# A change to a kernel

A Trainium2 kernel in raw Bass. Each change is traced through the code before it is run; then its result is given, and at the end why.

## The inputs

From the reference program:

~~~python
kernel_name = 'mk_early_fusion_d1_tok_img256_r4_36b31c'
~~~

The reference program's inputs, by name, type and shape:

~~~text
x: float32 [64, 64, 64, 64]
txt: float32 [64, 128, 64]
L0_tok_ln_q_w: float32 [64]
L0_tok_ln_q_b: float32 [64]
L0_tok_Wq: float32 [64, 64]
L0_tok_ln_kv_w: float32 [64]
L0_tok_ln_kv_b: float32 [64]
L0_tok_Wkv: float32 [128, 64]
L0_tok_proj_w: float32 [64, 64]
L0_tok_proj_b: float32 [64]
L0_attn_gamma: float32 [64]
L0_attn_beta: float32 [64]
L0_attn_Wq: float32 [64, 256]
L0_attn_Wk: float32 [64, 256]
L0_attn_Wv: float32 [64, 256]
L0_attn_Wg: float32 [64, 256]
L0_attn_bg: float32 [256]
L0_attn_Wo: float32 [256, 64]
L0_attn_bo: float32 [64]
L0_ffn_route_id: int32 [64]
L0_ffn_Wi: float32 [128, 64]
L0_ffn_bi: float32 [128]
L0_ffn_Wr: float32 [2, 16, 128, 128]
L0_ffn_br: float32 [2, 16, 128]
L0_ffn_Ws: float32 [2, 1, 128, 128]
L0_ffn_bs: float32 [2, 1, 128]
L0_ffn_Wo: float32 [64, 128]
L0_ffn_bo: float32 [64]
~~~

## The kernel

This version passes the check below. Parts that the changes do not touch are left out, as marked.

~~~python
from contextlib import ExitStack
import numpy as np
import concourse.bass as bass
from concourse import mybir
ALU = mybir.AluOpType
ACT = mybir.ActivationFunctionType
AX = mybir.AxisListType.X
F32 = mybir.dt.float32
F16 = mybir.dt.float16
I32 = mybir.dt.int32
NEWTON = 3
ROOT_STEPS = 3 * NEWTON + 1
P = 128
EPS = 1e-5
def wait(eng, semaphore, value):
    if isinstance(value, int) and value <= 0:
        return
    eng.wait_ge(semaphore, value)
def spread(ap, axis, count):
    ap = ap.unsqueeze(axis)
# ... lines 21 to 36 stand in the diff
    def sb(self, name, shape, dtype=F32):
        return self.stack.enter_context(self.nc.sbuf_tensor(self.prefix + name, shape, dtype))
    def ps(self, name, shape, dtype=F32):
        return self.stack.enter_context(self.nc.psum_tensor(self.prefix + name, shape, dtype))
    def sem(self, name):
        return self.stack.enter_context(self.nc.semaphore(self.prefix + name))
def setup_weights(nc, m, w, k):
    with ExitStack() as stack:
        t = Memory(nc, stack)
        C = 64
        wkv = t.sb("wkv", [P, C])
        wv = t.sb("wv", [C, C])
        wq2 = t.sb("wq2", [C, 2, C])
        proj2 = t.sb("proj2", [C, 2, C])
        kvw_row = t.sb("kvw_row", [P, C])
        kvb_row = t.sb("kvb_row", [C, C])
        wkv_sum = t.sb("wkv_sum", [P, 1])
        wkv2 = t.sb("wkv2", [P, 2, C])
        wvb = t.sb("wvb", [C, C])
        vbias = t.sb("vbias", [C, 1])
        ones = t.sb("ones", [C, P])
        vbias_cols = t.sb("vbias_cols", [C, P])
        projT = t.sb("projT", [C, C])
        projb_row = t.sb("projb_row", [P, C])
        qkvg = t.sb("qkvg", [P, 4, 256])
        qkvg_s = t.sb("qkvg_s", [P, 1024])
        wr = t.sb("wr", [P, 32, P])
        ws = t.sb("ws", [P, 2, P])
        brs = t.sb("brs", [32, P])
        bss = t.sb("bss", [32, P])
        wi = t.sb("wi", [P, 2, C])
        wi_s = t.sb("wi_s", [P, P])
        wo_nat = t.sb("wo_nat", [C, P])
        bank = [t.ps(f"sbank{i}", [P, 512]) for i in range(2)]
        loaded, zeroed, made = t.sem("loaded"), t.sem("zeroed"), t.sem("made")
        vec, product, moved = t.sem("vec"), t.sem("product"), t.sem("moved")
        n_loads = [0]
        with nc.Block() as block:
            @block.sync
            def _(sp):
                def load(dst, src):
                    sp.dma_start(dst, src).then_inc(loaded, 16)
                    n_loads[0] += 16
                load(wkv[:], w["tok_Wkv"])
                load(wv[:], w["tok_Wkv"][C:2 * C, :])
                for d in range(2):
                    load(wq2[:, d, :], w["tok_Wq"])
                    load(proj2[:, d, :], w["tok_proj_w"])
                    load(k.lnq_w[d * C:(d + 1) * C, :], w["tok_ln_q_w"].unsqueeze(1))
                    load(k.lnq_b[d * C:(d + 1) * C, :], w["tok_ln_q_b"].unsqueeze(1))
                    for n, name in enumerate(("attn_Wq", "attn_Wk", "attn_Wv", "attn_Wg")):
                        load(qkvg[d * C:(d + 1) * C, n, :], w[name])
                    load(wi[:, d, :], w["ffn_Wi"])
                load(kvw_row[:], w["tok_ln_kv_w"].partition_broadcast(P))
# ... lines 91 to 108 left out
            def _(pool):
# ... lines 110 to 120 left out
            def _(dve):
                def step(instruction):
                    steps[0] += 1
                    instruction.then_inc(vec, 1)
                    dve.wait_ge(vec, steps[0])
                dve.wait_ge(loaded, n_loads[0])
                dve.wait_ge(made, 2)
                for img in range(2):
                    step(dve.memset(k.centre[64 * img:64 * img + 64, 64 * img:64 * img + 64], -1.0 / C))
                step(dve.tensor_tensor(k.centre[:], k.centre[:], k.ident[:], ALU.add))
                step(dve.tensor_reduce(k.parity[:], k.ident[:].rearrange("p (t a) -> p a t", a=2), AX, ALU.add))
                step(dve.tensor_tensor(wkv[:], wkv[:], kvw_row[:], ALU.mult))
                step(dve.tensor_reduce(wkv_sum[:], wkv[:], AX, ALU.add))
                step(dve.tensor_scalar(wkv_sum[:], wkv_sum[:], -1.0 / C, None, ALU.mult))
                for d in range(2):
                    step(dve.tensor_scalar(wkv2[:, d, :], wkv[:], wkv_sum[:, 0:1], None, ALU.add))
                step(dve.tensor_tensor(wvb[:], wv[:], kvb_row[:], ALU.mult))
                step(dve.tensor_reduce(vbias[:], wvb[:], AX, ALU.add))
                step(dve.tensor_scalar(vbias_cols[:], ones[:], vbias[:, 0:1], None, ALU.mult))
                step(dve.tensor_scalar(qkvg_s[:], qkvg[:].rearrange("p a b -> p (a b)"), 64.0, None, ALU.mult))
# ... lines 141 to 145 left out
                for hi, lo, whole in split:
                    step(dve.tensor_copy(hi, whole))
                    step(dve.tensor_tensor(lo, whole, hi, ALU.subtract))
                for n in range(2):
                    step(dve.tensor_tensor(ws[:, n, :], ws[:, n, :], k.ident[:], ALU.add))
                    for e in range(16):
                        step(dve.tensor_tensor(wr[:, 16 * n + e, :], wr[:, 16 * n + e, :], ws[:, n, :], ALU.add))
                step(dve.tensor_tensor(brs[:], brs[:], bss[:], ALU.add))
                def copy(n, dst, src, scale=1.0):
                    dve.wait_ge(product, n + 1)
                    dve.tensor_scalar(dst, src, scale, None, ALU.mult).then_inc(moved, 1)
                def halves(n, dst, src_of, scale=1.0):
                    dve.wait_ge(product, n + 1)
                    dve.tensor_scalar(dst[0:64, 0:64], src_of(0), scale, None, ALU.mult)
                    dve.tensor_scalar(dst[64:128, 64:128], src_of(1), scale, None, ALU.mult).then_inc(moved, 1)
# ... lines 161 to 170 left out
                for half in range(2):
                    last = dve.tensor_tensor(k.tok_const[:, 64 * half:64 * half + 64], bank[0][:, 0:64],
                                             projb_row[:], ALU.add)
                last.then_inc(moved, 1)
                dve.wait_ge(product, 6)
                dve.tensor_scalar(wi_s[:], bank[1][:, 0:128], 64.0, None, ALU.mult).then_inc(moved, 1)
                dve.wait_ge(moved, 6)
                step(dve.tensor_copy(k.wi_hi[:], wi_s[:]))
                step(dve.tensor_tensor(k.wi_lo[:], wi_s[:], k.wi_hi[:], ALU.subtract))
# ... lines 180 to 184 left out
            def _(pe):
# ... lines 186 to 205 left out
def local_attention(nc, x, k):
    PAIRS, RING = 32, 4
    ROOTING = ROOT_STEPS + 1
    with ExitStack() as stack:
# ... lines 210 to 213 left out
        squares, var = t.sb("squares", [P, 34, 2]), t.sb("var", [P, 68])
        mean_sq = t.sb("mean_sq", [P, 4, 64])
        root, half_sq = t.sb("root", [P, 68]), t.sb("half_sq", [P, 68])
        rstd = [t.sb(f"rstd{i}", [P, 34, 2]) for i in range(2)]
# ... lines 218 to 236 left out
        feat_part, feat_done, x_turned, squared = t.sem("feat_part"), t.sem("feat_done"), t.sem("x_turned"), t.sem("squared")
        feat_turned, feat_ready, feat_squared = t.sem("feat_turned"), t.sem("feat_ready"), t.sem("feat_squared")
        rooting, rstd_ready = t.sem("rooting"), t.sem("rstd_ready")
# ... lines 240 to 247 left out
        def over_pairs(eng, first, body, tail):
# ... lines 249 to 251 left out
            with eng.Fori(1, PAIRS // RING - 1) as g:
                for slot in range(RING):
                    body(g * RING + slot, slot)
            for slot in range(RING):
                body(PAIRS - RING + slot, slot)
            tail()
        def known(r, least, most):
            return not isinstance(r, int) or least <= r <= most
        with nc.Block() as block:
            @block.sync
            def _(sp):
                def load(r, slot):
                    if known(r, RING, PAIRS):
# ... lines 265 to 276 left out
            def _(pool):
                def features(r, slot, half):
# ... lines 279 to 282 left out
                    pool.tensor_tensor(f1[:], xp[:, 0, :], xp[:, 1, :], ALU.add).then_inc(feat_part, 1)
                    for i in (2, 3):
                        pool.wait_ge(feat_part, 4 * u + i - 1)
                        pool.tensor_tensor(f1[:], f1[:], xp[:, i, :], ALU.add).then_inc(feat_part, 1)
                    pool.wait_ge(feat_part, 4 * u + 3)
                    f = f1[:].rearrange("p (t j) -> p t j", j=4)
                    pool.tensor_tensor(f2[:], f[:, :, 0:2], f[:, :, 2:4], ALU.add).then_inc(feat_part, 1)
                    pool.wait_ge(feat_part, 4 * u + 4)
                    wait(pool, feat_turned, r - 1)
                    pool.tensor_tensor(feat_ch[slot % 2][:, half, :], f2[:, :, 0], f2[:, :, 1], ALU.add).then_inc(feat_done, 1)
                def sum_pixels(u, par):
                    wait(pool, wv_done, 4 * u + 4)
                    w = wv[par]
                    for n, half in enumerate((8, 4, 2)):
                        pool.tensor_tensor(w[:, 0:half], w[:, 0:half], w[:, half:2 * half], ALU.add).then_inc(agg_part, 1)
                        pool.wait_ge(agg_part, 3 * u + n + 1)
                    wait(pool, agg_n_ready, u - 1)
                    pool.tensor_tensor(agg[par][:], w[:, 0], w[:, 1], ALU.add).then_inc(agg_ready, 1)
                def first():
                    for r in range(2):
                        for half in range(2):
                            features(r, r, half)
                def body(r, slot):
                    more = known(r, 0, PAIRS - 3)
                    if more:
                        features(r + 2, (slot + 2) % RING, 0)
                    if known(r, 1, PAIRS):
                        sum_pixels(2 * r - 1, 1)
                    if more:
                        features(r + 2, (slot + 2) % RING, 1)
                    sum_pixels(2 * r, 0)
                over_pairs(pool, first, body, lambda: sum_pixels(2 * PAIRS - 1, 1))
            @block.scalar
            def _(act):
                def copy(dst, src, after, count, done, scale=1.0):
                    act.wait_ge(after, count)
                    act.activation(dst, src, ACT.Copy, scale=scale).then_inc(done, 1)
                def square_pixels(r, half, i):
                    step = 8 * r + 4 * half + i
                    act.wait_ge(x_turned, step + 1)
                    if half == 0 and i == 0:
                        wait(act, rooting, ROOTING * (r - 1) + 1)
                    for j in range(4):
                        for img in range(2):
                            group = 16 * half + 4 * i + j
                            act.activation(x_bank[i % 2][:, j, img], x_bank[i % 2][:, j, img], ACT.Square,
                                           accum_out=squares[:, group, img:img + 1]).then_inc(squared, 1)
                def patch_means(r, slot):
                    wait(act, feat_c_ready, r - 1)
                    copy(feat[slot % 2][:], q_bank[:, 0:256], feat_turned, r + 1, feat_ready, 1.0 / 16)
                    wait(act, feat_squared, 4 * r)
                    for n in range(4):
                        act.activation(mean_sq[:, n], q_bank[:, 256 + 64 * n:320 + 64 * n], ACT.Square, scale=1.0 / 16,
                                       accum_out=squares[:, 32 + n // 2, n % 2:n % 2 + 1]).then_inc(feat_squared, 1)
                def affine_means(r):
                    act.wait_ge(q_turned, r + 1)
                    act.activation(q_hatT[:], q_bank[:, 0:256], ACT.Identity, bias=k.lnq_b[:, 0:1],
                                   scale=k.lnq_w[:, 0:1]).then_inc(q_hatT_ready, 1)
                def move_queries(r, slot):
                    wait(act, kq_done, 8 * (r - 2) + 8)
                    copy(q[slot % 2][:].rearrange("p a b -> p (a b)"), q_bank[:, 256:512], q_mm, r + 1, q_ready)
                def exponential(u, par):
                    act.wait_ge(shifted, u + 1)
                    act.activation(expo[par][:], logit[par][:], ACT.Exp).then_inc(exp_ready, 1)
                def turned(u):
                    copy(aggT[:], a_bank[:, 0:128], agg_turned, u + 1, aggT_ready)
                def first():
                    for half in range(2):
# ... lines 351 to 375 stand in the diff
                    turned(2 * PAIRS - 1)
                over_pairs(act, first, body, tail)
            @block.tensor
            def _(pe):
                def turn_pixels(r, slot, half, i):
                    step = 8 * r + 4 * half + i
                    if half == 0 and i == 0:
                        loaded(pe, r, slot)
                    wait(pe, squared, 8 * step - 8)
                    pixels = x_pair[slot][:, i, 512 * half:512 * half + 512].rearrange("p (t j) -> p j t", j=4)
                    for j in range(4):
                        last = pe.matmul(x_bank[i % 2][:, j].rearrange("p m c -> p (m c)"), pixels[:, j, :], k.centre[:],
                                         start=True, stop=True)
                    last.then_inc(x_turned, 1)
                def prepare_a(r, slot):
                    pe.wait_ge(feat_done, 2 * r + 2)
                    wait(pe, q_ready, r)
                    for half in range(2):
                        pe.transpose(q_bank[:, P * half:P * half + P], feat_ch[slot % 2][:, half, :], k.ident[:])
                    for half in range(2):
                        last = pe.matmul(q_bank[:, 256 + P * half:256 + P * half + P], feat_ch[slot % 2][:, half, :],
                                         k.centre[:], start=True, stop=True)
                    last.then_inc(feat_turned, 1)
                def prepare_b(r, slot):
                    pe.wait_ge(q_hat_ready, r + 1)
                    for half in range(2):
                        last = pe.transpose(q_bank[:, P * half:P * half + P],
                                            q_hat[:, P * half:P * half + P], k.ident[:])
                    last.then_inc(q_turned, 1)
                def queries(r, slot):
                    pe.wait_ge(q_hatT_ready, r + 1)
                    for half in range(2):
                        last = pe.matmul(q_bank[:, 256 + P * half:256 + P * half + P], q_hatT[:, P * half:P * half + P],
                                         k.w_q[:], start=True, stop=True)
                    last.then_inc(q_mm, 1)
                def project_pixels(u, slot, half, i, banks, weights, done, used):
                    wait(pe, used, 4 * u + i - 1)
                    pixels = x_pair[slot][:, i, 512 * half:512 * half + 512].rearrange("p (t j) -> p j t", j=4)
                    for j in range(4):
                        last = pe.matmul(banks[i % 2][:, j, :], pixels[:, j, :], weights[:], start=True, stop=True)
                    last.then_inc(done, 1)
                def keys(u, slot, half, i):
                    project_pixels(u, slot, half, i, k_bank, k.w_k, k_mm, kq_done)
                def values(u, slot, half, i):
                    project_pixels(u, slot, half, i, v_bank, k.w_v, v_mm, wv_done)
                def turn(u):
                    pe.wait_ge(agg_n_ready, u + 1)
                    wait(pe, h_ready, u)
                    pe.transpose(a_bank[:, 0:P], agg_n[:], k.ident[:]).then_inc(agg_turned, 1)
                def project(u):
                    pe.wait_ge(aggT_ready, u + 1)
                    pe.matmul(a_bank[:, P:2 * P], aggT[:], k.w_proj[:], start=True, stop=True).then_inc(proj_mm, 1)
                def first():
                    for half in range(2):
# ... lines 430 to 435 stand in the diff
                    for half in range(2):
# ... lines 437 to 448 stand in the diff
                        if before:
                            turn(u - 2)
                        if more and half == 0:
# ... lines 452 to 457 stand in the diff
                    for u in (2 * PAIRS - 2, 2 * PAIRS - 1):
                        turn(u)
                        project(u)
# ... lines 461 to 481 stand in the diff
                    dve.scalar_tensor_tensor(out=q_hat[:].rearrange(view, g=4), in0=q_bank[:, 256:512].rearrange(view, g=4),
                                             scalar=1.0 / 16, in1=spread(rstd[slot % 2][:, 32:34].rearrange("p g m -> p (g m)"), 2, 64),
                                             op0=ALU.mult, op1=ALU.mult).then_inc(q_hat_ready, 1)
                def residual(r, slot):
                    wait(dve, h_ready, 2 * (r - 2) + 2)
                    dve.wait_ge(feat_ready, r + 1)
                    dve.tensor_tensor(feat_c[slot % 2][:].rearrange("p (f m) -> p f m", f=2),
                                      feat[slot % 2][:].rearrange("p (f m) -> p f m", f=2),
                                      spread(k.tok_const[:], 1, 2), ALU.add).then_inc(feat_c_ready, 1)
                def score(u, r, slot, half, i):
                    dve.wait_ge(k_mm, 4 * u + i + 1)
                    dve.tensor_tensor(kq[:, 4 * i:4 * i + 4, :], k_bank[i % 2][:],
                                      spread(q[slot % 2][:, half, :], 1, 4), ALU.mult).then_inc(kq_done, 1)
                def sum_scores(u, half):
                    dve.wait_ge(kq_done, 4 * u + 4)
                    wait(dve, exp_ready, u - 1)
                    dve.tensor_reduce(logit[half][:], kq[:].rearrange("p n (h d) -> p (n h) d", d=8), AX, ALU.add).then_inc(logits_raw, 1)
                def shift(u, r, slot, par):
                    half = par
                    dve.wait_ge(logits_raw, u + 1)
                    dve.wait_ge(rstd_ready, r + 1)
                    rs = rstd[slot % 2][:, 16 * half:16 * half + 16].rearrange("p g m -> p (g m)")
                    dve.tensor_tensor(logit[par][:].rearrange("p (a h) -> p a h", h=8),
                                      logit[par][:].rearrange("p (a h) -> p a h", h=8),
                                      spread(rs, 2, 8), ALU.mult).then_inc(logits_ready, 1)
                    dve.wait_ge(logits_ready, u + 1)
                    dve.tensor_reduce(top[:], logit[par][:].rearrange("p (n g) -> p g n", g=16), AX, ALU.max).then_inc(top_ready, 1)
                    dve.wait_ge(top_ready, u + 1)
                    dve.tensor_tensor(logit[par][:].rearrange("p (n g) -> p n g", g=16),
                                      logit[par][:].rearrange("p (n g) -> p n g", g=16),
                                      spread(top[:], 1, 16), ALU.subtract).then_inc(shifted, 1)
                def weights(u, slot, half):
                    dve.wait_ge(exp_ready, u + 1)
                    wait(dve, wv_done, 4 * u)
                    rs = rstd[slot % 2][:, 16 * half:16 * half + 16].rearrange("p g m -> p (g m)")
                    dve.tensor_tensor(weight[:].rearrange("p (a h) -> p a h", h=8),
                                      expo[half][:].rearrange("p (a h) -> p a h", h=8),
                                      spread(rs, 2, 8), ALU.mult).then_inc(weight_ready, 1)
                    dve.tensor_reduce(denom[:], expo[half][:].rearrange("p (n g) -> p g n", g=16), AX, ALU.add).then_inc(denom_ready, 1)
                    dve.wait_ge(denom_ready, u + 1)
                    dve.reciprocal(inv[half][:], denom[:]).then_inc(inv_ready, 1)
                    dve.wait_ge(weight_ready, u + 1)
                    wait(dve, agg_ready, u - 1)
                def weigh(u, half, i):
                    dve.wait_ge(v_mm, 4 * u + i + 1)
                    dve.tensor_tensor(wv[half][:, 4 * i:4 * i + 4, :].rearrange("p n (h d) -> p (n h) d", d=8),
                                      v_bank[i % 2][:].rearrange("p n (h d) -> p (n h) d", d=8),
                                      spread(weight[:, 64 * i:64 * i + 64], 2, 8), ALU.mult).then_inc(wv_done, 1)
                def normalise(u, half):
                    dve.wait_ge(agg_ready, u + 1)
                    dve.wait_ge(inv_ready, u + 1)
                    wait(dve, agg_turned, u)
                    dve.tensor_tensor(agg_n[:].rearrange("p (g d) -> p g d", d=8),
                                      agg[half][:].rearrange("p (g d) -> p g d", d=8),
                                      spread(inv[half][:], 2, 8), ALU.mult).then_inc(agg_n_ready, 1)
                def finish(u, r, slot, half):
                    dve.wait_ge(proj_mm, u + 1)
                    dve.wait_ge(feat_c_ready, r + 1)
                    dve.tensor_tensor(k.h_tok[:, bass.ds(2 * r, 2), half, :],
                                      a_bank[:, P:2 * P].rearrange("p (m c) -> p m c", m=2),
# ... lines 542 to 547 stand in the diff
                    more, nxt, prev = known(r, 0, PAIRS - 2), (slot + 1) % RING, (slot - 1) % RING
                    before = known(r, 1, PAIRS)
                    for half in range(2):
                        u = 2 * r + half
                        if half or before:
                            weights(u - 1, slot if half else prev, 1 - half)
                        dve.wait_ge(q_ready, r + 1)
                        for i in range(4):
                            score(u, r, slot, half, i)
                            if half or before:
# ... lines 558 to 566 stand in the diff
                        if more and half:
                            residual(r + 1, nxt)
                def tail():
                    last = PAIRS - 1
                    weights(2 * last + 1, RING - 1, 1)
                    for i in range(4):
                        weigh(2 * last + 1, 1, i)
                    for half in range(2):
                        normalise(2 * last + half, half)
                        finish(2 * last + half, last, RING - 1, half)
                over_pairs(dve, first, body, tail)
def normalise_and_turn(nc, tokens, target_of, stores, var_scale, var_add, k, affine):
    ALL, GROUPS = 192, 24
    chunks, banks = ALL // GROUPS, GROUPS // 8
    with ExitStack() as stack:
        t = Memory(nc, stack, "attn_" if affine else "ffn_")
        stats = t.sb("stats", [P, ALL // 2, 2, 3])
        var, root, half_sq, rstd = (t.sb(n, [P, ALL]) for n in ("var", "root", "half_sq", "rstd"))
        normed = [t.sb(f"normed{i}", [P, GROUPS, 64]) for i in range(2)]
        split = [t.sb(f"split{i}", [P, GROUPS, 2, 64], F16) for i in range(2)]
        bank = [t.ps(f"turn{i}", [P, 8, P], F16) for i in range(2 * banks)]
        stored, measured, rooting, rstd_ready = t.sem("stored"), t.sem("measured"), t.sem("rooting"), t.sem("rstd_ready")
        centred, scaled, weighted, norm_ready = t.sem("centred"), t.sem("scaled"), t.sem("weighted"), t.sem("norm_ready")
        hi_ready, split_ready, turned, moved = t.sem("hi_ready"), t.sem("split_ready"), t.sem("turned"), t.sem("moved")
        def over_chunks(eng, body, tail=None):
            for c in range(2):
                body(c, c)
            with eng.Fori(1, chunks // 2) as g:
                for c in range(2):
                    body(2 * g + c, c)
            if tail:
                tail()
        def started(n):
            return not isinstance(n, int) or n >= 0
        with nc.Block() as block:
            @block.sync
            def _(sp):
                for dst, src in stores:
                    sp.dma_start(dst, src).then_inc(stored, 16)
                sp.wait_ge(stored, 16 * len(stores))
            @block.vector
            def _(dve):
                with dve.Fori(0, chunks) as c:
                    for i in range(GROUPS // 2):
                        dve.bn_stats(stats[:, bass.ds(c * (GROUPS // 2) + i, 1)].rearrange("p g m s -> p (g m s)"),
                                     tokens[:, bass.ds(c * GROUPS + 2 * i, 2), :].rearrange("p m c -> p c m")).then_inc(measured, 1)
                dve.wait_ge(measured, ALL // 2)
                count = [0]
                def step(instruction):
                    instruction.then_inc(rooting, 1)
                    count[0] += 1
# ... lines 618 to 625 stand in the diff
                    z = normed[par]
                    wait(dve, split_ready, n - 1)
                    dve.tensor_tensor(z[:], tokens[:, bass.ds(n * GROUPS, GROUPS), :],
                                      means[:, bass.ds(n * GROUPS, GROUPS), 1:2].to_broadcast([P, GROUPS, 64]),
                                      ALU.subtract).then_inc(centred, 1)
                    dve.wait_ge(centred, n + 1)
                    dve.tensor_tensor(z[:], z[:], rstd[:, bass.ds(n * GROUPS, GROUPS)].unsqueeze(2).to_broadcast([P, GROUPS, 64]),
                                      ALU.mult).then_inc(scaled if affine else norm_ready, 1)
                    if affine:
                        dve.wait_ge(scaled, n + 1)
                        dve.tensor_tensor(z[:], z[:], spread(k.gamma_row[:], 1, GROUPS), ALU.mult).then_inc(weighted, 1)
                def second_part(n, par):
                    dve.wait_ge(hi_ready, n + 1)
                    dve.tensor_tensor(split[par][:, :, 1, :], normed[par][:], split[par][:, :, 0, :],
                                      ALU.subtract).then_inc(split_ready, 1)
                def body(n, par):
                    normalise(n, par)
                    if started(n - 1):
                        second_part(n - 1, 1 - par)
                over_chunks(dve, body, lambda: second_part(chunks - 1, 1))
            if affine:
                @block.gpsimd
                def _(pool):
                    def body(n, par):
                        pool.wait_ge(weighted, n + 1)
                        pool.tensor_tensor(normed[par][:], normed[par][:], spread(k.beta_row[:], 1, GROUPS),
                                           ALU.add).then_inc(norm_ready, 1)
                    over_chunks(pool, body)
            @block.tensor
            def _(pe):
                def body(n, par):
                    pe.wait_ge(split_ready, n + 1)
                    for a in range(banks):
                        wait(pe, moved, banks * (n - 2) + a + 1)
                        for i in range(8):
                            last = pe.transpose(bank[par * banks + a][:, i, :],
                                                split[par][:, 8 * a + i].rearrange("p s c -> p (s c)"), k.ident16[:])
                        last.then_inc(turned, 1)
                over_chunks(pe, body)
            @block.scalar
            def _(act):
                def first_part(n, par):
                    act.wait_ge(norm_ready, n + 1)
                    wait(act, turned, banks * (n - 1))
                    act.activation(split[par][:, :, 0, :], normed[par][:], ACT.Copy).then_inc(hi_ready, 1)
                def move(n, par):
                    for a in range(banks):
                        act.wait_ge(turned, banks * n + a + 1)
                        act.activation(target_of(n, a), bank[par * banks + a][:], ACT.Copy).then_inc(moved, 1)
                def body(n, par):
                    first_part(n, par)
                    if started(n - 1):
                        move(n - 1, 1 - par)
                over_chunks(act, body, lambda: move(chunks - 1, 1))
def tied_scores(nc, zT, h_half, h_source, k):
    with ExitStack() as stack:
# ... lines 682 to 699 left out
        with nc.Block() as block:
            @block.sync
            def _(sp):
# ... lines 703 to 705 left out
            def _(pe):
# ... lines 707 to 736 left out
            def _(act):
# ... lines 738 to 743 left out
            def _(dve):
                for u in range(len(UNITS)):
                    for a in range(1, 16, 2):
                        move(dve, u, a, moved_v, lambda o, i: dve.tensor_scalar(o, i, 1.0 / 64, None, ALU.mult))
                dve.wait_ge(summed, len(UNITS))
                scale = 32 ** -0.5 * 384 ** -0.5
                for h in range(2):
                    last = dve.tensor_scalar(score[64 * h:64 * h + 64], s_bank[64 * h:64 * h + 64, :, h, :], scale, None, ALU.mult)
# ... lines 752 to 757 left out
                dve.tensor_reduce(denom[:], score[:], AX, ALU.add).then_inc(vec, 1)
# ... lines 759 to 761 left out
                for a in range(2):
                    last = dve.tensor_tensor(att2[:, :, :, a], score[:], spread(inv[:], 2, 64), ALU.mult)
                last.then_inc(vec, 1)
                for g in range(4):
                    dve.wait_ge(att_turned, g + 1)
                    for h in range(2):
                        last = dve.tensor_tensor(k.att_blocks[:, 2 * g + h].rearrange("p (s a) -> p s a", a=2),
                                                 spread(t_bank[g % 2][:, 64 * h:64 * h + 64], 2, 2),
                                                 spread(k.parity[:], 1, 64), ALU.mult)
                    last.then_inc(att_used, 1)
def tied_output(nc, zT, h_half, k):
    CH, CHUNKS, PEEL, LAG = 8, 24, 4, 3
    with ExitStack() as stack:
# ... lines 775 to 798 left out
        with nc.Block() as block:
            @block.gpsimd
            def _(pool):
                pool.tensor_tensor(h_half, h_half, spread(k.attn_bo_row[:], 1, 192), ALU.add).then_inc(biased, 1)
            @block.tensor
            def _(pe):
# ... lines 805 to 821 left out
                def turn(n, par, a):
# ... lines 823 to 838 left out
                def body(n, par):
                    for a in range(4):
# ... lines 841 to 846 left out
                        if inside(n - 2):
                            turn(n - 2, par, a)
# ... lines 849 to 852 left out
            def _(act):
# ... lines 854 to 875 left out
            def _(dve):
                def bias_gates(n, par, a):
                    dve.wait_ge(g_mm, 4 * n + a + 1)
                    wait(dve, gated_ready, 4 * (n - 2) + 4)
                    dve.scalar_tensor_tensor(out=gate[par][:, 2 * a:2 * a + 2], in0=g_bank[a % 2][:], scalar=1.0 / 64,
                                             in1=spread(k.bg_row[:], 1, 2), op0=ALU.mult, op1=ALU.add).then_inc(gate_raw, 1)
                def multiply(n, par, a):
# ... lines 883 to 886 left out
                    dve.tensor_tensor(gated[par][:, :, 64 * a:64 * a + 64].rearrange(view, h=2), o_bank[a % 2][:],
                                      gate[par][:, :, 64 * a:64 * a + 64].rearrange(view, h=2), ALU.mult).then_inc(gated_ready, 1)
                def add(n):
                    dve.wait_ge(out_mm, 4 * n + 4)
                    dve.wait_ge(biased, 1)
                    dve.tensor_tensor(h_half[:, bass.ds(n * CH, CH), :], h_half[:, bass.ds(n * CH, CH), :], r_bank[:],
                                      ALU.add).then_inc(added, 1)
                def body(n, par):
                    for a in range(4):
                        if inside(n):
                            bias_gates(n, par, a)
                        if a == 0 and inside(n - 3):
                            add(n - 3)
# ... lines 900 to 902 left out
def feed_forward(nc, zT, h_dram, out, k):
    B, L, RING = 64, 384, 4
    with ExitStack() as stack:
        t = Memory(nc, stack)
        w_sel = [t.sb(f"w_sel{i}", [P, 2, P + 1]) for i in range(RING)]
        hid = [[t.sb(f"hid{n}_{i}", [P, L]) for i in range(2)] for n in range(3)]
        res = [t.sb(f"res{i}", [P, 3, 64]) for i in range(RING)]
        final = [t.sb(f"final{i}", [P, 3, 64]) for i in range(RING)]
        bank = [[t.ps(f"ff_bank{n}_{i}", [P, 512]) for i in range(2)] for n in range(4)]
# ... lines 912 to 929 left out
        with nc.Block() as block:
            @block.gpsimd
            def _(pool):
# ... lines 933 to 939 left out
            def _(sp):
# ... lines 941 to 953 left out
            def _(pe):
                def layer(n, b, slot):
# ... lines 956 to 966 left out
                    elif n < 3:
# ... lines 968 to 982 left out
            def _(act):
# ... lines 984 to 996 left out
            def _(dve):
                def hidden(b, slot):
# ... lines 999 to 1001 left out
                    dve.tensor_scalar(hid[1][par][:], bank[1][par][:, 0:L], w_sel[slot][:, 0, P:P + 1], 0.0,
                                      ALU.add, ALU.max).then_inc(relu[1], 1)
                def finish(b, slot):
                    dve.wait_ge(res_ready[slot], count(16, b, slot))
                    dve.tensor_tensor(res[slot][:], res[slot][:], spread(k.ffn_bo_row[:], 1, 3), ALU.add).then_inc(res_biased, 1)
# ... lines 1007 to 1010 left out
                    dve.tensor_tensor(final[slot][:], bank[3][slot % 2][:, 0:192].rearrange("p (j c) -> p j c", j=3),
                                      res[slot][:], ALU.add).then_inc(final_ready, 1)
                def body(b, slot):
                    for n, step in ((3, finish), (1, hidden)):
                        if inside(b - n):
                            step(b - n, (slot - n) % RING)
# ... lines 1017 to 1032 left out
def early_fusion(nc, x, w, out):
# ... lines 1034 to 1037 left out
    with ExitStack() as outer:
# ... lines 1039 to 1050 left out
        normalise_and_turn(nc, tokens, lambda n, a: columns[:, bass.ds(n * 24 + 8 * a, 8), :],
                           stores, (1 + EPS) / C, EPS * EPS, k, True)
# ... lines 1053 to 1055 left out
        normalise_and_turn(nc, h_half, lambda n, a: z2[:, bass.ds(n * 24 + 8 * a, 8), :],
                           [(h2_dram.rearrange(halves, a=2), h_half)], 1.0 / C, EPS, k, False)
# ... lines 1058 to 1073 left out
~~~

## The check

Each version is built for the chip and then run in the instruction-level simulator with its race detector on. The run must end, and the outputs must be finite and agree with the reference within bounds. A version can fail by a data race, a semaphore race, a deadlock, NaN or inf, wrong values, a read of memory that it has not written, or a refusal by the build. The simulator fills memory that was never written with NaN and refuses most reads of bytes that still belong to an earlier tile.

## Change 1, to the kernel above

~~~diff
--- before.py
+++ after.py
@@ -21,16 +21,13 @@
     shape = list(ap.shape)
     shape[axis] = count
     return ap.to_broadcast(shape)
-def inverse_root(dve, step, out_step, var, root, half_sq, out):
+def guess_root(dve, step, var, root):
     step(dve.tensor_scalar(root.bitcast(I32), var.bitcast(I32), 1, None, ALU.logical_shift_right))
     step(dve.tensor_scalar(root.bitcast(I32), root.bitcast(I32), -1.0, float(0x5F3759DF), ALU.mult, ALU.add))
-    for turn in range(NEWTON):
-        step(dve.scalar_tensor_tensor(out=half_sq, in0=root, scalar=-0.5, in1=root, op0=ALU.mult, op1=ALU.mult))
-        step(dve.tensor_tensor(half_sq, half_sq, var, ALU.mult))
-        if turn == NEWTON - 1:
-            out_step(lambda: dve.scalar_tensor_tensor(out=out, in0=half_sq, scalar=1.5, in1=root, op0=ALU.add, op1=ALU.mult))
-        else:
-            step(dve.scalar_tensor_tensor(out=root, in0=half_sq, scalar=1.5, in1=root, op0=ALU.add, op1=ALU.mult))
+def newton_root(dve, step, var, root, half_sq, out):
+    step(dve.scalar_tensor_tensor(out=half_sq, in0=root, scalar=-0.5, in1=root, op0=ALU.mult, op1=ALU.mult))
+    step(dve.tensor_tensor(half_sq, half_sq, var, ALU.mult))
+    return dve.scalar_tensor_tensor(out=out, in0=half_sq, scalar=1.5, in1=root, op0=ALU.add, op1=ALU.mult)
 class Memory:
     def __init__(self, nc, stack, prefix=""):
         self.nc, self.stack, self.prefix = nc, stack, prefix
@@ -351,25 +348,29 @@
                         for i in range(4):
                             square_pixels(0, half, i)
                     patch_means(0, 0)
+                    for i in range(4):
+                        square_pixels(1, 0, i)
+                    affine_means(0)
+                    move_queries(0, 0)
                 def body(r, slot):
                     more = known(r, 0, PAIRS - 2)
                     before = known(r, 1, PAIRS)
                     for half in range(2):
                         u = 2 * r + half
                         for i in range(4):
-                            if half == 0 and i == 2:
-                                affine_means(r)
-                                if before:
-                                    exponential(u - 1, 1)
-                                move_queries(r, slot)
-                            if half and i == 1:
-                                exponential(u - 1, 0)
-                            if more:
-                                square_pixels(r + 1, half, i)
+                            if i == 1 and (half or before):
+                                exponential(u - 1, 1 - half)
+                            if half and known(r, 0, PAIRS - 3):
+                                square_pixels(r + 2, 0, i)
+                            if half == 0 and more:
+                                square_pixels(r + 1, 1, i)
                         if before:
                             turned(u - 2)
                         if more and half == 0:
                             patch_means(r + 1, (slot + 1) % RING)
+                        if more and half:
+                            affine_means(r + 1)
+                            move_queries(r + 1, (slot + 1) % RING)
                 def tail():
                     exponential(2 * PAIRS - 1, 1)
                     turned(2 * PAIRS - 2)
@@ -430,6 +431,10 @@
                         for i in range(4):
                             turn_pixels(0, 0, half, i)
                     prepare_a(0, 0)
+                    for i in range(4):
+                        turn_pixels(1, 1, 0, i)
+                    prepare_b(0, 0)
+                    queries(0, 0)
                 def body(r, slot):
                     more, nxt, prev = known(r, 0, PAIRS - 2), (slot + 1) % RING, (slot - 1) % RING
                     before = known(r, 1, PAIRS)
@@ -437,12 +442,10 @@
                         u = 2 * r + half
                         place = (u - 1, slot, 0) if half else (u - 1, prev, 1)
                         for i in range(4):
-                            if half == 0 and i == 2:
-                                prepare_b(r, slot)
-                            if more:
-                                turn_pixels(r + 1, nxt, half, i)
-                            if half == 0 and i == 2:
-                                queries(r, slot)
+                            if half and known(r, 0, PAIRS - 3):
+                                turn_pixels(r + 2, (slot + 2) % RING, 0, i)
+                            if half == 0 and more:
+                                turn_pixels(r + 1, nxt, 1, i)
                             keys(u, slot, half, i)
                             if half or before:
                                 values(*place, i)
@@ -452,6 +455,9 @@
                             prepare_a(r + 1, nxt)
                         if before:
                             project(u - 2)
+                        if more and half:
+                            prepare_b(r + 1, nxt)
+                            queries(r + 1, nxt)
                 def tail():
                     for i in range(4):
                         values(2 * PAIRS - 1, RING - 1, 1, i)
@@ -461,21 +467,25 @@
                 over_pairs(pe, first, body, tail)
             @block.vector
             def _(dve):
-                def normalise_means(r, slot):
-                    dve.wait_ge(feat_squared, 4 * r + 4)
-                    dve.wait_ge(squared, 64 * r + 64)
-                    n = [ROOTING * r]
+                def root_part(r, slot, i):
+                    n = [ROOTING * r + (0, 3, 6, 9)[i]]
                     def step(instruction):
                         instruction.then_inc(rooting, 1)
                         n[0] = n[0] + 1
                         dve.wait_ge(rooting, n[0])
-                    step(dve.tensor_scalar(var[:], squares[:].rearrange("p g m -> p (g m)"), 1.0 / 64, EPS,
-                                           ALU.mult, ALU.add))
-                    def last(instruction):
+                    if i == 0:
+                        dve.wait_ge(feat_squared, 4 * r + 4)
+                        dve.wait_ge(squared, 64 * r + 64)
+                        step(dve.tensor_scalar(var[:], squares[:].rearrange("p g m -> p (g m)"), 1.0 / 64, EPS,
+                                               ALU.mult, ALU.add))
+                        guess_root(dve, step, var[:], root[:])
+                    elif i < NEWTON:
+                        step(newton_root(dve, step, var[:], root[:], half_sq[:], root[:]))
+                    else:
                         wait(dve, wv_done, 8 * (r - 1))
-                        instruction().then_inc(rstd_ready, 1)
-                    inverse_root(dve, step, last, var[:], root[:], half_sq[:],
-                                 rstd[slot % 2][:].rearrange("p g m -> p (g m)"))
+                        newton_root(dve, step, var[:], root[:], half_sq[:],
+                                    rstd[slot % 2][:].rearrange("p g m -> p (g m)")).then_inc(rstd_ready, 1)
+                def normalise_means(r, slot):
                     view = "p (g c) -> p g c"
                     dve.wait_ge(rstd_ready, r + 1)
                     wait(dve, q_turned, r)
@@ -542,6 +552,8 @@
                                       feat_c[slot % 2][:, P * half:P * half + P].rearrange("p (m c) -> p m c", m=2),
                                       ALU.add).then_inc(h_ready, 1)
                 def first():
+                    for i in range(4):
+                        root_part(0, 0, i)
                     normalise_means(0, 0)
                     residual(0, 0)
                 def body(r, slot):
@@ -558,9 +570,11 @@
                                 weigh(u - 1, 1 - half, i)
                             if before and i == 2:
                                 normalise(u - 2, half)
-                        sum_scores(u, half)
+                            if more and half:
+                                root_part(r + 1, nxt, i)
                         if more and half:
                             normalise_means(r + 1, nxt)
+                        sum_scores(u, half)
                         shift(u, r, slot, half)
                         if before:
                             finish(u - 2, r - 1, prev, half)
@@ -618,8 +632,10 @@
                     dve.wait_ge(rooting, count[0])
                 step(dve.tensor_scalar(var[:], stats[:, :, :, 2].rearrange("p g m -> p (g m)"), var_scale, var_add,
                                        ALU.mult, ALU.add))
-                inverse_root(dve, step, lambda instruction: instruction().then_inc(rstd_ready, 1),
-                             var[:], root[:], half_sq[:], rstd[:])
+                guess_root(dve, step, var[:], root[:])
+                for _ in range(NEWTON - 1):
+                    step(newton_root(dve, step, var[:], root[:], half_sq[:], root[:]))
+                newton_root(dve, step, var[:], root[:], half_sq[:], rstd[:]).then_inc(rstd_ready, 1)
                 dve.wait_ge(rstd_ready, 1)
                 means = stats[:].rearrange("p g m s -> p (g m) s")
                 def normalise(n, par):
~~~

### Trace

1. The hunks in the diff's order.
   - `inverse_root` becomes `guess_root` (2 steps) plus `newton_root` (2 steps and a returned third instruction). Tiles: `var`, `root`, `half_sq`.
   - ACT queue of `local_attention`: `first()` gains `square_pixels(1, 0, i)`, `affine_means(0)`, `move_queries(0, 0)`. The body takes the squares of pair r+2, half 0, during half 1. `exponential` is at i == 1. Touches `x_bank`, `squares`, `q_bank`, `rooting`, `squared`, `exp_ready`.
   - PE queue: the matching moves of `turn_pixels`, `prepare_b`, `queries`. Touches `x_bank`, `q_bank`, `x_pair` slot (slot + 2) % 4.
   - DVE queue: `root_part(r, slot, i)` carries a quarter of the root, with `n` starting at 0, 3, 6, 9. It is called inside half 1. `sum_scores` moves below `normalise_means`.
   - `normalise_and_turn`: the same root, by the new helpers.

2. Count of `rooting`. ROOT_STEPS = 3*3 + 1 = 10, so ROOTING = 11. Part 0 makes 1 + 2 = 3 increments. Parts 1 and 2 make 3 each, reaching 6 and 9. Part 3 makes 2 through `step`, reaching 11, and its last instruction raises `rstd_ready` instead. The starts 0, 3, 6, 9 fit, and each step waits on its own count, so same-engine read-after-write is guarded by a semaphore. `root` as both input and output in `newton_root` is the same elementwise form as before.

3. `normalise_and_turn`: 1 + 2 + 2*3 + 2 steps, then `.then_inc(rstd_ready, 1)` and `dve.wait_ge(rstd_ready, 1)`. The instruction sequence equals the old one. Nothing there changes.

4. Order of `squared`. ACT now issues pairs and halves as (0,0), (0,1), (1,0) in `first()`, then body 0 gives (1,1), (2,0), body 1 gives (2,1), (3,0). PE turns them in the same sequence. The step numbers 8*r + 4*half + i therefore still rise by one, and `wait(pe, squared, 8 * step - 8)` frees the bank used two steps earlier. At the end, `known(r, 0, PAIRS - 3)` stops at r = 29, which turns pair 31, half 0; body 30, half 0 turns (31,1). The counts close.

5. `first()` across the engines. PE: eight turns of pair 0, `prepare_a(0, 0)`, then turns of (1,0). Step 10 (i = 2) waits `squared` >= 72, which needs ACT's `square_pixels(1, 0, 0)`. That waits `rooting` >= 11*0 + 1 = 1. DVE's `root_part(0, 0, 0)` gives it after `feat_squared` >= 4 and `squared` >= 64, both raised by ACT earlier, in the pair-0 squares and `patch_means(0, 0)`. DVE then finishes the root to 11, raises `rstd_ready`, and writes `q_hat`. PE's `prepare_b(0, 0)`, ACT's `affine_means(0)`, PE's `queries(0, 0)` and ACT's `move_queries(0, 0)` follow in a chain through `q_hat_ready`, `q_turned`, `q_hatT_ready`, `q_mm`. No cycle is found here. After `first()` `rooting` is 11.

6. `q_bank`, one PSUM bank. `prepare_b` waits `q_hat_ready`, which follows `rstd_ready`, which follows `feat_squared`, so ACT's reads of the bank have ended. `queries` waits `q_hatT_ready`, and `prepare_a(r+1)` waits `q_ready` r+1. Engines take turns by semaphore, as the Trainium skill's PSUM page asks for a bank that two engines use. No collision follows.

7. Body 0, half 0 (u = 0). PE: `turn_pixels(1, 1, 1, i)`, `keys(0, ...)`; then `prepare_a(1, 1)`, which waits `q_ready` >= 1, met in `first()`. ACT: no exponential (`half or before` is false); `square_pixels(1, 1, i)` has no rooting wait since half is 1; then `patch_means(1, 1)`, raising `feat_squared` to 8. `squared` reaches 128. DVE: `dve.wait_ge(q_ready, 1)`, scores 0 to 3, `sum_scores(0, 0)`, `shift(0, ...)`, so `shifted` is 1. All three can complete the half.

8. Body 0, half 1 (u = 1), ACT, i = 0. `if i == 1 and (half or before):` is false, so `exponential(0, 0)` is not yet issued. `if half and known(r, 0, PAIRS - 3):` is true, so `square_pixels(2, 0, 0)` is issued. It waits `x_turned` >= 17, which PE's `turn_pixels(2, 2, 0, 0)` supplies if pair 2 is loaded (the load lines are left out; Pool's `features(2, 2, 0)` uses the same pair already in this body). Then, with half == 0 and i == 0 for pair 2: `wait(act, rooting, ROOTING * (r - 1) + 1)` is 11*1 + 1 = 12.

9. Who raises `rooting` from 11 to 12? Only the first step of DVE's `root_part(1, 1, 0)`, called at half 1, i = 0, after `score(1, ...)` and `weigh(0, 0, 0)`. Its own waits, `feat_squared` >= 8 and `squared` >= 128, are already met by step 7. But what stands before it on the DVE queue?
   `if half or before: weights(u - 1, ...)` is true for half 1 and calls `weights(0, 0, 0)`, whose first line is `dve.wait_ge(exp_ready, u + 1)`, that is `exp_ready` >= 1.

10. Who raises `exp_ready` to 1? Only ACT's `exponential(0, 0)`, by `.then_inc(exp_ready, 1)`. It is issued in body 0, half 1, at i == 1, behind the blocked `square_pixels(2, 0, 0)` of i == 0. `first()` issues no exponential, and body 0, half 0 skips it. The Trainium skill's PSUM page calls the ScalarE and VectorE queues strict FIFO, so neither can pass its blocked wait.
   The cycle: ACT waits for `rooting` 12; DVE's step that gives it stands behind the wait for `exp_ready` 1; ACT's instruction that gives that stands behind the `rooting` wait.

11. Could it be an artefact of one trip? Middle trip, r = 5: ACT at half 1, i = 0 waits `rooting` 11*6 + 1 = 67, from `root_part(6, ...)`, behind `weights(10, ...)` needing `exp_ready` 11, from `exponential(10, 0)` at i = 1. The same cycle holds. In the old body the square of pair r+1, half 0, at half 0, i = 0 waited for a root done in the previous body, so the later exponential did no harm. The last trips, 30 and 31, lack the square, but are never reached.

12. Remaining places. `sum_scores` below `normalise_means` reads `kq` and writes `logit`, neither touched by the root; `shift` still waits `logits_raw`. `rstd[slot % 2]` for r+1 is written after `wait(dve, wv_done, 8 * r)`, which covers `weights` through u = 2r - 1, the last reader of that buffer. `squares` for r+2 is protected by the very `rooting` wait that blocks. No race is seen before the stall.

13. Weighing: the cycle of steps 8 to 10 is met in the first body trip on every schedule, since each wait has a single source. No earlier fault follows from the printed lines. The forecast is a hang in `local_attention`, pair 0, half 1, with ACT stopped on `rooting` >= 12 and DVE on `exp_ready` >= 1.

Verdict before the run: it deadlocks (chance of passing: 2 in 100).

### Result

The version deadlocked.

~~~text
DeadlockException: Deadlock detected!
simulate(): machine quiescent with 60 timeline(s) still parked — deadlock:
  core 0 I-12611: parked on SemWait { wait: SyncWait { sync_type: semaphore, id: 114, ant_name: Some("feat_turned"), wait_mode: sem_ge_reg, wait_value: None, wait_reg: Some("SP_tmp_433") }, receive_overhead_ns: 0 }
  core 0 I-1443: parked on SemWait { wait: SyncWait { sync_type: semaphore, id: 117, ant_name: Some("rooting"), wait_mode: sem_ge_imm, wait_value: Some(12), wait_reg: None }, receive_overhead_ns: 8 }
  core 0 I-2699: parked on SemWait { wait: SyncWait { sync_type: semaphore, id: 113, ant_name: Some("squared"), wait_mode: sem_ge_imm, wait_value: Some(136), wait_reg: None }, receive_overhead_ns: 29 }
[cut]
~~~

## Trying a fix

Steps 8 to 10 found this: `rooting` 12 is ACT's wait, and `squared` 136 is PE's for step 18, pair 2, half 0, i = 2. The message is cut. `exponential` must precede the blocked square; moving it ahead keeps the new root schedule.

~~~diff
--- before.py
+++ after.py
@@ -359,5 +359,5 @@
                         u = 2 * r + half
                         for i in range(4):
-                            if i == 1 and (half or before):
+                            if i == 0 and (half or before):
                                 exponential(u - 1, 1 - half)
                             if half and known(r, 0, PAIRS - 3):
~~~

`exponential(u - 1, ...)` waits only for `shifted` u, which the previous half supplies. DVE then passes `weights`, and PE's first keys and values need no pending square, so `root_part` can raise `rooting`. The instruction counts stay the same. In half 0 the exponential also moves ahead of a square, but its `shifted` needs nothing behind it on ACT. The remaining risk is a race hidden by the stall, or a load condition in the left-out lines. Chance of passing: 88 in 100.

The patched version passed the check.

The run confirms that the reordered queue ends with right outputs and no reported race; the patched version was not run on a chip. The patch cures the cycle. "`exponential` must precede the blocked square" is too strong: issuing part 0 of `root_part` before `weights` in half 1 also breaks it. In half 0, where no `rooting` wait stands, the move puts one square behind the exponential, an order that breaking the cycle did not need.

## Why change 1 failed

An engine with a strict FIFO queue must issue what another engine needs to reach a result before it waits for that result; ScalarE and VectorE have such queues, as step 10 says. In the starting kernel the square of pair r + 1 waited for the root of pair r, finished one body earlier. A chip would hang too (not run): the skill's page on hangs lists unsatisfiable waits.

The trace in hindsight. The forecast was right. Steps 8 to 10 decided it, and they hold: the message shows a park on `rooting` 12. It names no engine, but DVE's own wait for 12 follows the instruction that raises it, so the parked wait is ACT's. DVE's park in step 13 stays likely, because the shown message names no such wait.

Step 8 sets aside the left-out load lines, and the verdict does not need them. Step 12's findings of no race in `rstd` and `squares` are borne out by the patched version, within the simulator.

To carry over. When a change moves a block so that one engine waits for a later result of another, follow that producer's queue back to its earlier waits, through any third engine too, and check that what they need from the first engine is issued there before its wait for that result.
